# A change to a kernel

A Trainium2 kernel in raw Bass. Each change is traced through the code before it is run; then its result is given, and at the end why.

## The inputs

The reference program's inputs, by name, type and shape:

~~~text
L0_attn_x: float32 [2, 2048, 512]
L0_attn_norm_scale: float32 [512]
L0_attn_in_proj_w: float32 [512, 2312]
L0_attn_conv_weight: float32 [4, 1024]
L0_attn_conv_bias: float32 [1024]
L0_attn_A_log: float32 [8]
L0_attn_dt_bias: float32 [8]
L0_attn_D: float32 [1024]
L0_attn_out_proj_w: float32 [1024, 512]
L0_ffn_router_w: float32 [64, 512]
L0_ffn_router_bias: float32 [64]
L0_ffn_gate_w: float32 [64, 128, 512]
L0_ffn_up_w: float32 [64, 128, 512]
L0_ffn_down_w: float32 [64, 512, 128]
L0_ffn_sh_gate_w: float32 [2, 512, 512]
L0_ffn_sh_up_w: float32 [2, 512, 512]
L0_ffn_sh_down_w: float32 [2, 512, 512]
~~~

## The kernel

This version passes the check below. Parts that the changes do not touch are left out, as marked.

~~~python
from contextlib import ExitStack
import concourse.bass as bass
from concourse import mybir
ALU = mybir.AluOpType
ACT = mybir.ActivationFunctionType
F32 = mybir.dt.float32
F32R = mybir.dt.float32r
BF16 = mybir.dt.bfloat16
U32 = mybir.dt.uint32
AX_X = mybir.AxisListType.X
P = 128
BATCH, SEQ, D = 2, 2048, 512
# ... lines 13 to 16 left out
ROW = D + 2 * K + 1
# ... lines 18 to 24 left out
TR = BR // P
BS = 256
NS = T // BS
TS = BS // P
# ... lines 29 to 35 left out
EU = 3
# ... lines 37 to 46 left out
DI, NH, DS, CONV = 1024, 8, 128, 4
HP = DI // NH
CI = DI // P
BM = 256
NM = T // BM
TM = BM // P
XM = 3
LO_AT = 32
CR = LO_AT + NH
PROJ = 2 * DI + NH + 2 * DS
SPLIT_COL = NH + 6 * P
# ... lines 58 to 62 left out
def is_(n, value):
    return isinstance(n, int) and n == value
def wait(engine, sem, value):
    if not is_(value, 0):
        engine.wait_ge(sem, value)
def wait_apart(c, ne, *waits):
    waits = [(sem, value if isinstance(value, int) else ne.to_reg(value)) for sem, value in waits if not is_(value, 0)]
# ... lines 70 to 74 left out
class Region:
    def __init__(self, nc, tag, first):
        self.nc, self.tag, self.next = nc, tag, first
    def __call__(self, name, shape, dt=F32, like=None, past=0):
# ... lines 79 to 83 left out
        at = self.next
        self.next += (size + 31) // 32 * 32
        return self.nc.alloc_sbuf_tensor_at(f"{self.tag}_{name}", shape, dt, offset=at)
# ... lines 87 to 98 left out
def make_constants(nc, c, pool):
    built = c.built
    g = nc.gpsimd
    g.memset(c.ones[:], 1.0).then_inc(built, 1)
    g.memset(c.ident[:], 0.0).then_inc(built, 1)
# ... lines 104 to 107 left out
    g.memset(c.picks[:], 0.0).then_inc(built, 1)
# ... lines 109 to 111 left out
    g.affine_select(out=c.ident[:], in_=c.ident[:], compare_op=ALU.not_equal, fill=1.0, base=0,
                    pattern=[[-1, P]], channel_multiplier=1).then_inc(built, 1)
    g.affine_select(out=c.upto[:], in_=c.ones[:], compare_op=ALU.is_ge, fill=0.0, base=0,
                    pattern=[[1, P]], channel_multiplier=-1).then_inc(built, 1)
    g.affine_select(out=c.before[:], in_=c.ones[:], compare_op=ALU.is_ge, fill=0.0, base=-1,
# ... lines 117 to 119 left out
    g.affine_select(out=c.picks[:], in_=c.picks[:], compare_op=ALU.not_equal, fill=1.0, base=0,
# ... lines 121 to 124 left out
    g.affine_select(out=c.picks[:], in_=c.picks[:], compare_op=ALU.not_equal, fill=1.0, base=-LO_AT,
# ... lines 126 to 132 left out
    g.tensor_copy(c.ones_bf[:], c.ones[:]).then_inc(built, 1)
# ... lines 134 to 136 left out
def ffn(nc, tag, c, sems, src, acc, xg, turned, shw, routw, routb, ew, first_token, clear_slots, merge_all, prior=None):
# ... lines 138 to 146 left out
    with ExitStack() as ctx:
# ... lines 148 to 154 left out
        sb = Region(nc, tag, c.first_byte)
        w_hi, w_lo = sb("w_hi", [P, SHW], F32R), sb("w_lo", [P, SHW], F32R)
        w_at, gap = c.first_byte, LINE - 64
        sb = Region(nc, tag, c.first_byte + SHARED_AT)
        hts_hi, hts_lo = [None, None], [None, None]
        hts_hi[0], hts_lo[0] = sb("hts_hi0", [P, KD, BS], F32R, w_at, gap), sb("hts_lo0", [P, KD, BS], F32R, w_at, gap)
        sb = Region(nc, tag, c.first_byte + HS_AT)
# ... lines 162 to 188 left out
        rows = [ex(f"rows{u}", [P, ROW]) for u in range(EU)]
# ... lines 190 to 237 left out
        norms = lambda at: at // TS + 1 if at < TR else at // TR + 2
# ... lines 239 to 271 left out
        def sync(sp):
# ... lines 273 to 277 left out
            def load_pair(q):
# ... lines 279 to 287 left out
                sp.dma_start(rows[u][:], xg_q[q]).then_inc(rows_loaded[u], 16)
# ... lines 289 to 313 left out
            def load_router():
                sp.dma_start(r_raw, routw.rearrange("p (k e) -> p k e", k=KD)).then_inc(small_loaded, 16)
                sp.dma_start(rbias[:], routb.to_broadcast([P, E])).then_inc(small_loaded, 16)
# ... lines 317 to 379 left out
        def gpsimd(pool):
            g_ = nc.gpsimd
            def inv_std(r):
                for at, n in [(0, TS), (TS, TS)] if r == 0 else [(r * TR, TR)]:
                    pool.wait_ge(var_ready, norms(at))
                    g_.tensor_tensor(rstd[:, at:at + n], var_eps[:, at:at + n], c.neg_half[:, 0:n],
                                     ALU.pow).then_inc(rstd_ready, 1)
            def send_rows(r, first, count):
                if first == 0:
                    wait_apart(c, g_, (slots_cleared, 16 if clear_slots else 0), (slot_ready, r + 1))
                for at in range(first, first + count):
                    j = at // K
                    g_.indirect_dma_start(
                        out=xg, out_offset=bass.IndirectOffsetOnAxis(ap=slot_now[r % HR][:, at:at + 1], axis=0),
                        in_=hr[r % HR][:, j, :], in_offset=None, bounds_check=SLOTS - 1,
                        oob_is_err=False).then_inc(rows_sent[r % HR], 16)
            def clear_acc(i):
                first = (NR + 1) * BS
                n = (2 * HALF - first) // (CLEARS * P)
                at = first + i * n * P
                pool.dma_start(acc[at:at + n * P, :].rearrange("(p a) d -> p a d", p=P),
                               zeros[:, 0:D].unsqueeze(1).to_broadcast([P, n, D])).then_inc(acc_cleared, 16)
# ... lines 402 to 412 left out
            def merge(first, rows, done):
                pool.dma_start(acc[first:first + rows, :], acc[HALF + first:HALF + first + rows, :], accum_op=ALU.add,
# ... lines 415 to 417 left out
            def program():
# ... lines 419 to 422 left out
                if clear_slots:
                    n = SLOTS // P
                    pool.wait_ge(w_lo_done, PIECES)
                    pool.dma_start(xg.rearrange("(p a) d -> p (a d)", p=P).rearrange("p (n m) -> p n m", n=n),
                                   zeros[:, :].unsqueeze(1).to_broadcast([P, n, ROW])).then_inc(slots_cleared, 16)
# ... lines 428 to 482 left out
        def scalar(act):
            a = nc.scalar
            def split(o):
# ... lines 486 to 489 left out
                a.activation(w_hi[:, i * PIECE:(i + 1) * PIECE], stage[slot_of[o]], ACT.Copy).then_inc(w_hi_done, 1)
            def normed(b):
# ... lines 492 to 499 left out
                for j in range(TS):
                    at = b * TS + j
                    a.activation(hs[:, j, :], rows_of[:, j, :], ACT.Identity,
                                 bias=neg_mean[:, at:at + 1]).then_inc(hs_mid, 1)
                for j in range(TS):
                    at = b * TS + j
                    act.wait_ge(hs_mid, own(b) * TS - TS + j + 1)
                    a.activation(hs[:, j, :], hs[:, j, :], ACT.Identity,
                                 scale=rstd[:, at:at + 1]).then_inc(hs_ready, 1)
            def turned_s(b, half):
                act.wait_ge(ts_full, 2 * own(b) - 1 + half)
                a.activation(hts_hi[b % 2][:, 2 * half:2 * half + 2, :], turned_in(b, half)[:, :, :], ACT.Copy).then_inc(hts_hi_ready, 1)
# ... lines 512 to 516 left out
            def product_hi(i):
# ... lines 518 to 520 left out
                a.activation(act_hi[:, i % 2, :, :], prod[:, i % 2, :, :], ACT.Copy).then_inc(act_hi_ready, 1)
            def turned_r(r, k):
# ... lines 523 to 528 left out
                a.activation(htr_hi[:, k % 2, :], p_x0[:], ACT.Copy).then_inc(htr_hi_ready, 1)
            def turn_logits(r):
# ... lines 531 to 534 left out
                a.activation(logit_t[:], p_x1[:], ACT.Copy).then_inc(logit_t_ready, 1)
# ... lines 536 to 538 left out
            def rows_out(q):
                act.wait_ge(xt_full, q + 1)
                a.activation(xt[:, q % 2, :, :], p_x0[:, :].rearrange("p (k t) -> p k t", k=KD), ACT.Copy).then_inc(xt_ready, 1)
# ... lines 542 to 546 left out
            def expert_out(q):
# ... lines 548 to 550 left out
                a.activation(y[q % EY][:], p_x2[:], ACT.Copy).then_inc(y_ready, 1)
# ... lines 552 to 571 left out
            def program():
# ... lines 573 to 581 left out
                a.activation(r_both[:, :, 0, :], r_view, ACT.Copy).then_inc(r_split, 1)
# ... lines 583 to 617 left out
        def tensor(pe):
# ... lines 619 to 623 left out
            def turn_s(b, half):
# ... lines 625 to 627 left out
                for kk in range(2):
                    k = 2 * half + kk
                    for j in range(TS):
                        mm = t.matmul(turned_in(b, half)[:, kk, j * P:(j + 1) * P], hs[:, j, k * P:(k + 1) * P], c.ident[:],
# ... lines 632 to 667 left out
            def turn_r(r, k):
# ... lines 669 to 671 left out
                for j in range(TR):
                    mm = t.matmul(p_x0[:, j * P:(j + 1) * P], hr[r % HR][:, j, k * P:(k + 1) * P], c.ident[:],
# ... lines 674 to 701 left out
            def turn_rows(q):
                pe.wait_ge(rows_loaded[q % EU], 16 * (q // EU + 1))
                wait(pe, xt_ready, q)
                for k in range(KD):
                    mm = t.matmul(p_x0[:, k * P:(k + 1) * P], rows[q % EU][:, k * P:(k + 1) * P], c.ident[:],
# ... lines 707 to 718 left out
            def turn_prod(q):
                pe.wait_ge(eprod_ready, q + 1)
                wait(pe, pt_ready, q)
                t.matmul(p_x1[:, 2 * F:2 * F + P], eprod[:, q % 2, :], c.ident[:],
# ... lines 723 to 795 left out
        def vector(dve):
# ... lines 797 to 826 left out
            def norm_apply(r):
# ... lines 828 to 830 left out
                for j in range(TR):
                    at = r * TR + j
                    v.tensor_scalar(hr[u][:, j, 0:D], xr[:, j, :], mv[:, at, 0:1], rstd[:, at:at + 1],
# ... lines 834 to 839 left out
            def choose_best(r):
# ... lines 841 to 845 left out
                v.tensor_tensor(biased[:], p_logit, rbias[:].unsqueeze(1).to_broadcast([P, TR, E]), ALU.add)
                link(v.tensor_reduce(top_logit[:], p_logit, AX_X, ALU.max))
                v.tensor_tensor(expo[:], p_logit, top_logit[:].unsqueeze(2).to_broadcast([P, TR, E]),
# ... lines 849 to 856 left out
            def mark_chosen(r):
                link(v.tensor_tensor(
                    onehot[:].rearrange("p j k e -> p (j k) e"),
                    c.expert_no[:].unsqueeze(1).to_broadcast([P, TR * K, E]),
                    choice[:].rearrange("p j k -> p (j k)").unsqueeze(2).to_broadcast([P, TR * K, E]),
                    ALU.is_equal))
                with nc.allow_low_precision(reason="a sum of zeros and at most one 1"):
                    v.tensor_reduce(chosen[:], onehot[:].rearrange("p j k e -> p j e k"), AX_X,
                                    ALU.add).then_inc(chosen_ready, 1)
            def assign_slots(r):
# ... lines 867 to 871 left out
                link(v.tensor_tensor(picked[:], onehot[:], place[:].unsqueeze(2).to_broadcast([P, TR, K, E]), ALU.mult))
# ... lines 873 to 877 left out
            def assign_weights(r):
                u = r % HR
                dve.wait_ge(expo_ready, r + 1)
                link(v.tensor_tensor(picked[:], onehot[:], expo[:].unsqueeze(2).to_broadcast([P, TR, K, E]), ALU.mult))
# ... lines 882 to 884 left out
                v.tensor_tensor(hr[u][:, :, R_WEIGHT:R_WEIGHT + K], weight[:],
                                wsum[:].unsqueeze(2).to_broadcast([P, TR, K]), ALU.mult).then_inc(slot_ready, 1)
# ... lines 887 to 909 left out
            def know(q):
                u = q % EU
                token = rows[u][:, R_TOKEN:R_TOKEN + 1]
# ... lines 913 to 915 left out
                link(v.scalar_tensor_tensor(hit[:], rows[u][:, R_SLOT:R_SLOT + K], c.slot_no[:, q:q + 1],
                                            rows[u][:, R_WEIGHT:R_WEIGHT + K], ALU.is_equal, ALU.mult))
# ... lines 918 to 1013 left out
            return part
        f.sp, f.pool, f.act, f.pe, f.dve = (
            sync(nc.sync), gpsimd(nc.gpsimd), scalar(nc.scalar), tensor(nc.tensor), vector(nc.vector))
        f.up_full, f.down_done, f.acc_ready, f.added, f.ts_full, f.act_hi_ready, f.y_full = (
            up_full, down_done, acc_ready, added, ts_full, act_hi_ready, y_full)
        f.TURNED = 2 * own(NS - 1)
        f.BEFORE_LAST_ADDED, f.ALL_ADDED = block_added[NS - 2], ALL_ADDED
        return f
def mamba(nc, c, s, src, dst, ins, prior):
    src_b = src[0:T, :].rearrange("(b j p) d -> b p j d", p=P, j=TM)
    odd_b = src[HALF:HALF + T, :].rearrange("(b j p) d -> b p j d", p=P, j=TM)
    dst_b = dst.rearrange("(b j p) d -> b p j d", p=P, j=TM)
    DT0, B0, C0, SSM0, GATE0 = 0, NH, NH + DS, NH + 2 * DS, NH + 2 * DS + DI
    OUTC = 1024
    IN_PIECES, OUT_PIECES = len(IN_WIDTHS), CI * D // OUTC
    N_PIECES = IN_PIECES + OUT_PIECES
    B_PIECES = (PROJ - SPLIT_COL) // (2 * P)
    STAGES = 4
    SLOT_OF = [0, 1, 2, 3, 0, 1, 2, 3, 2, 0, 1, 0, 1, 0]
    UPFRONT = IN_PIECES - 1
    SSM_PIECE, GATE_PIECE = 2, 2 + CI // 2
    HALO = CONV - 1
    CLEARED = len([name for name in prior.sems if name not in OWN])
    JOBS = 5 + 2 * CI
    J_DT, J_C, J_B, J_TOK, J_CUM = 0, 1, 2, 3, 6
    J_SSM = [4, 5, 7, 8, 9, 10, 11, 12]
    J_GATE = list(range(13, 21))
    IN_X, IN_Y = [J_GATE[2], J_GATE[3]], [None, J_GATE[4]]
    RING = [job for job in range(JOBS) if job not in IN_X + IN_Y]
    with ExitStack() as ctx:
        def ps(name, shape, dt=F32):
            return ctx.enter_context(nc.psum_tensor(f"m_{name}", shape, dt))
        def sem(name):
            return s(f"m_{name}")
        sb = Region(nc, "m", c.first_byte + ROUTED_AT)
        w_at, gap = c.first_byte, LINE - 64
        wi_a = (sb("wi_a_hi", [P, KD, SPLIT_COL - NH], F32R, w_at), sb("wi_a_lo", [P, KD, SPLIT_COL - NH], F32R, w_at))
        w_dt = sb("w_dt", [P, KD, CR], F32R)
        h, bt = sb("h", [P, TM, D]), sb("bt", [P, BM])
        ht_hi, ht_lo = sb("ht_hi", [P, KD, BM], F32R, w_at, gap), sb("ht_lo", [P, KD, BM], F32R, w_at, gap)
        sb.next += (w_at - sb.next) % LINE
        both, x = Region(nc, "m", sb.next), [None] * XM
        stage = [sb("stage0", [P, KD * 2 * P]), sb("stage1", [P, KD * 2 * P])]
        y_hi, y_lo = [both("y_hi0", [P, CI, P], F32R)], [both("y_lo0", [P, CI, P], F32R)]
        nscale, convw, convb, dskip = sb("nscale", [P, KD]), sb("convw", [P, CI, CONV]), sb("convb", [P, CI]), sb("dskip", [P, CI])
        dtb, a_neg = sb("dtb", [P, NH]), sb("a_neg", [P, NH])
# ... lines 1060 to 1078 stand in the diff
        wi_b_hi = sb("wi_b_hi", [P, B_PIECES, KD, 2 * P], F32R)
        wo_hi = sb("wo_hi", [P, CI, D], F32R)
        both = Region(nc, "m", sb.next)
        gate = sb("gate", [P, CI, BM])
        y_hi.append(both("y_hi1", [P, CI, P], F32R))
        y_lo.append(both("y_lo1", [P, CI, P], F32R))
        wi_b = wi_b_hi, sb("wi_b_lo", [P, B_PIECES, KD, 2 * P], F32R)
        wo_lo = sb("wo_lo", [P, CI, D], F32R)
        xt = sb("xt", [P, CI, BM])
        sb = Region(nc, "m", c.first_byte + SHARED_AT)
        both = Region(nc, "m", sb.next)
        ssm = sb("ssm", [P, CI, HALO + BM])
        stage += [both("stage2", [P, KD * 2 * P]), both("stage3", [P, KD * 2 * P])]
        sb = Region(nc, "m", c.first_byte + HS_AT)
        x[2], x[1] = sb("x2", [P, TM, D]), sb("x1", [P, TM, D])
        cdec_both = sb("cdec", [P, TM, NH, P])
        decay_both = sb("decay", [P, TM, NH, P])
        cdec, decay = [cdec_both[:, j, :, :] for j in range(TM)], [decay_both[:, j, :, :] for j in range(TM)]
        xdt_both = sb("xdt", [P, TM, NH, HP])
        xdt = [xdt_both[:, j, :, :] for j in range(TM)]
        xs, state = sb("xs", [P, NH, HP]), sb("state", [P, NH, HP])
        def wi(first, n):
            if first == DT0:
                return w_dt[:, :, 0:NH], w_dt[:, :, LO_AT:CR]
            if first < SPLIT_COL:
                return [part[:, :, first - NH:first - NH + n] for part in wi_a]
            i, at = divmod(first - SPLIT_COL, 2 * P)
            return [part[:, i, :, at:at + n] for part in wi_b]
        p_x, p_y, p_cr, p_ab = (ps(name, [P, 2, 512]) for name in ("p_x", "p_y", "p_cr", "p_ab"))
        def ab_of(job):
            for bank, jobs in ((p_x, IN_X), (p_y, IN_Y)):
                if job in jobs:
                    return bank[:, jobs.index(job), :]
            return p_ab[:, RING.index(job) % 2, :]
        heads = lambda t: t[:, :, :].rearrange("p b (h q) -> p (b h) q", q=P)
        wide = lambda t: t[:, :, :].rearrange("p b (h q) -> p (b h) q", q=BM)
        HH = NH // 2
        flat = lambda t: t[:, :, :].rearrange("p a b -> p (a b)")
        piece_loaded = [sem(f"piece_loaded{i}") for i in range(STAGES)]
        small_loaded, w_hi_done, w_lo_done = sem("small_loaded"), sem("w_hi_done"), sem("w_lo_done")
        a_exp, set_up, gap_set = sem("a_exp"), sem("set_up"), sem("gap_set")
        x_loaded, x_stored = [sem(f"x_loaded{u}") for u in range(XM)], [sem(f"x_stored{u}") for u in range(XM)]
        x_added, odd_loaded = [sem(f"x_added{u}") for u in range(XM)], sem("odd_loaded")
        var_ready, inv_ready, h_ready = sem("var_ready"), sem("inv_ready"), sem("h_ready")
        t_full, ht_hi_ready, ht_ready = sem("t_full"), sem("ht_hi_ready"), sem("ht_ready")
        ab_full, ab_free, cb_full, cb_ready = sem("ab_full"), sem("ab_free"), sem("cb_full"), sem("cb_ready")
        nabs_ready, soft_ready, la_ready = sem("nabs_ready"), sem("soft_ready"), sem("la_ready")
        soft_exp = sem("soft_exp")
        pick_ready, cum_t_ready, cum_hi_ready, cum_lo_ready = (
            sem("pick_ready"), sem("cum_t_ready"), sem("cum_hi_ready"), sem("cum_lo_ready"))
# ... lines 1129 to 1139 left out
        def piece(i):
            at = stage[SLOT_OF[i]]
            if i < IN_PIECES:
                first, n = sum(IN_WIDTHS[:i]), IN_WIDTHS[i]
                hi, lo = wi(first, n)
                return ins["winp"][:, KD * first:KD * (first + n)], KD * n, [
                    (at[:, k * n:(k + 1) * n], hi[:, k, :], lo[:, k, :], nscale[:, k:k + 1]) for k in range(KD)]
            cols = slice((i - IN_PIECES) * OUTC, (i - IN_PIECES + 1) * OUTC)
            return ins["wout"][:, cols], OUTC, [(at[:, 0:OUTC], flat(wo_hi)[:, cols], flat(wo_lo)[:, cols], None)]
# ... lines 1149 to 1151 left out
        def sync(sp):
# ... lines 1153 to 1159 left out
            def early():
# ... lines 1161 to 1164 left out
                sp.dma_start(dtb[:], ins["dtb"].to_broadcast([P, NH])).then_inc(small_loaded, 16)
                sp.dma_start(a_neg[:], ins["alog"].to_broadcast([P, NH])).then_inc(small_loaded, 16)
# ... lines 1167 to 1193 left out
        def gpsimd(pool):
# ... lines 1195 to 1211 left out
            def block_(n):
                def decay_state(j):
                    pool.wait_ge(etot_ready, n * TM + j + 1)
                    pool.wait_ge(state_ready, n * TM + j + 1)
                    g.tensor_tensor(state_dec[:], state[:], etot[:, j, :].unsqueeze(2).to_broadcast([P, NH, HP]),
                                    ALU.mult).then_inc(state_dec_ready, 1)
                def decay_inputs(j):
# ... lines 1219 to 1221 left out
                    g.tensor_tensor(xs[:], xdt[j][:], to_end[:, j, :].unsqueeze(2).to_broadcast([P, NH, HP]),
                                    ALU.mult).then_inc(xs_ready, 1)
                decay_state(0)
                for i in range(2):
                    pool.wait_ge(cdec_exp, n * 2 + i + 1)
                    part = cdec_both[:, :, i * HH:(i + 1) * HH, :]
                    g.tensor_tensor(part, part, ct[:, :].rearrange("p (j t) -> p j t", j=TM).unsqueeze(2).to_broadcast(
                        [P, TM, HH, P]), ALU.mult).then_inc(cdec_ready, 1)
                if n + 2 < NM:
                    add_odd(n + 2)
                if not is_(n, NM - 1):
                    inv_std(n + 1)
                else:
                    phase.follow.pool.early()
                decay_inputs(0)
                if not is_(n, NM - 1):
                    decay_inputs(1)
                    decay_state(1)
            def first():
                pool.wait_ge(x_loaded[0], 16)
                pool.wait_ge(odd_loaded, 16)
            def early():
                inv_std(0)
            def program():
                add_odd(1)
                for n in range(NM):
                    if n == 4:
                        clear_prior()
                    block_(n)
            part = Names()
            part.first, part.early, part.program = first, early, program
            return part
        def scalar(act):
            a = nc.scalar
            def split(i):
                act.wait_ge(piece_loaded[SLOT_OF[i]], 16 * uses(i))
                for at, hi, _, scale in piece(i)[2]:
                    ins_ = a.activation(hi, at, ACT.Identity if scale is not None else ACT.Copy,
                                        **({"scale": scale} if scale is not None else {}))
                ins_.then_inc(w_hi_done, 1)
            def turned(n):
                for r in range(2):
                    act.wait_ge(t_full, n * 2 + r + 1)
                    a.activation(ht_hi[:, 2 * r:2 * r + 2, :], p_cr[:, r, :].rearrange("p (k t) -> p k t", k=2),
                                 ACT.Copy).then_inc(ht_hi_ready, 1)
            def copy_job(n, job, out, rows=P):
                act.wait_ge(ab_full, n * JOBS + job + 1)
                cols = out.free_size()
                part = ab_of(job)[0:rows, 0:cols]
                a.activation(out, part if len(out.shape) == 2 else part.rearrange("p (j q) -> p j q", j=out.shape[1]),
# ... lines 1272 to 1278 stand in the diff
            def tokens_out(n):
                wait(act, s_full, n * TM)
                copy_job(n, J_TOK, tok[:, :])
            def softplus(n):
                act.wait_ge(nabs_ready, n + 1)
                a.activation(nabs[:], nabs[:], ACT.Exp).then_inc(soft_exp, 1)
                act.wait_ge(soft_exp, n + 1)
                a.activation(nabs[:], nabs[:], ACT.Ln, bias=c.ones[:, 0:1]).then_inc(soft_ready, 1)
            def block_(n):
                def ssm_job(m):
                    act.wait_ge(ab_full, n * JOBS + J_SSM[m] + 1)
                    if m == 0:
                        act.wait_ge(halo_ready, n + 1)
                        wait(act, y_ready, n * TM)
                    a.activation(xt[:, m, :], ab_of(J_SSM[m])[:, 0:BM], ACT.Identity,
                                 bias=convb[:, m:m + 1], scale=convw[:, m, HALO:CONV]).then_inc(tap_ready, 1)
                    a.activation(ssm[:, m, HALO:], ab_of(J_SSM[m])[:, 0:BM], ACT.Copy).then_inc(ab_free, 1)
                    if is_(n, 0) and UPFRONT + m < N_PIECES:
                        split(UPFRONT + m)
                ssm_job(0)
                ssm_job(1)
                wait(act, diff_ready, n * (TM * NH))
                act.wait_ge(ab_full, n * JOBS + J_CUM + 1)
                wait(act, cum_lo_ready, n)
                a.activation(cum_t[:], ab_of(J_CUM)[0:NH, BM:2 * BM], ACT.Copy).then_inc(cum_t_ready, 1)
                copy_job(n, J_CUM, cum[:, :, :, :].rearrange("p a j h -> p (a j h)"))
                act.wait_ge(cum_t_ready, n + 1)
                wait(act, cr_full, n * TM)
                a.activation(cum_rows[0:NH, :], cum_t[:], ACT.Copy).then_inc(cum_hi_ready, 1)
                wait_apart(c, a, (ab_free, n * JOBS + J_CUM + 1), (state_dec_ready, n * TM))
                a.activation(etot[:, 0, :], cum[:, 1, 0, :], ACT.Exp, bias=c.cut[:, n:n + 1]).then_inc(etot_ready, 1)
                a.activation(etot[:, 1, :], cum[:, 1, 1, :], ACT.Exp).then_inc(etot_ready, 1)
                act.wait_ge(to_end_ready, n + 1)
                a.activation(to_end[:], to_end[:], ACT.Exp).then_inc(ends_ready, 1)
                ssm_job(2)
                def carried(i):
                    wait_apart(c, a, (cr_full, n * 2 + i + 1), (y_full, n * TM))
                    for j in range(TM):
                        bias = {"bias": c.cut[:, n:n + 1]} if j == 0 else {}
                        ins_ = a.activation(cdec[j][:, i * HH:(i + 1) * HH, :], wide(p_cr)[:, :, j * P:(j + 1) * P],
                                            ACT.Exp, **bias)
                    ins_.then_inc(cdec_exp, 1)
                def within(i):
                    act.wait_ge(diff_ready, (n * 2 + i) * NH + NH)
                    part = decay_both[:, :, i * HH:(i + 1) * HH, :]
                    a.activation(part, part, ACT.Exp).then_inc(decay_exp, 1)
# ... lines 1325 to 1328 left out
                def gate_job(m):
                    if m == 0:
                        wait(act, out_full, n * TM)
                    copy_job(n, J_GATE[m], gate[:, m, :])
# ... lines 1333 to 1344 left out
                for m in range(2, 6):
                    gate_job(m)
                silu_half(1)
                for m in range(6, CI):
                    gate_job(m)
                if is_(n, NM - 1):
                    act.wait_ge(cleared, CLEARED)
                    phase.follow.act.early(0)
                act.wait_ge(ab_free, n * JOBS + J_GATE[7] + 1)
                a.activation(gate[:], gate[:], ACT.Silu).then_inc(gate_ready, 1)
                if not is_(n, NM - 1):
                    turned(n + 1)
                    head(n + 1)
                else:
                    phase.follow.act.early(1)
                for j in range(TM):
                    more = j == 1 and n + 1 < NM
                    if more:
                        tokens_out(n + 1)
                    act.wait_ge(y_gated, n * TM + j + 1)
                    if j == 0 and n > 0:
                        act.wait_ge(out_full, n * TM - 1)
                    a.activation(y_hi[j][:], xt[:, :, j * P:(j + 1) * P], ACT.Copy).then_inc(y_hi_ready, 1)
                    if more:
                        softplus(n + 1)
                if is_(n, NM - 1):
                    phase.follow.act.early(2)
            def early(u):
                if u == 0:
                    act.wait_ge(small_loaded, 96)
                    a.activation(a_neg[:], a_neg[:], ACT.Exp).then_inc(a_exp, 1)
                    a.activation(w_dt[:, :, NH:LO_AT], c.ones[:, 0:LO_AT - NH].unsqueeze(1).to_broadcast([P, KD, LO_AT - NH]),
                                 ACT.Copy, scale=0.0).then_inc(gap_set, 1)
                    split(0)
                    split(1)
                    split(2)
                if u == 1:
                    split(3)
                    freed(0)
                    split(4)
                    split(5)
                if u == 2:
                    freed(1)
                    split(6)
                    split(7)
                if u == 3:
# ... lines 1391 to 1399 stand in the diff
                head(0)
                tokens_out(0)
                softplus(0)
                act.wait_ge(prior.down_done, NS * UN)
                act.wait_ge(prior.added, prior.BEFORE_LAST_ADDED)
                for n in range(NM):
                    block_(n)
            part = Names()
            part.early, part.program = early, program
            return part
        def tensor(pe):
            t = nc.tensor
            def three(out, l_hi, l_lo, r_hi_, r_lo_, first, last):
                t.matmul(out, l_hi, r_hi_, start=first, stop=False)
                t.matmul(out, l_hi, r_lo_, start=False, stop=False)
                return t.matmul(out, l_lo, r_hi_, start=False, stop=last)
            def turn(n):
                pe.wait_ge(h_ready, n * TM + TM)
                wait(pe, diff_ready, n * (TM * NH))
                for k in range(KD):
                    for j in range(TM):
                        mm = t.matmul(p_cr[:, k // 2, (k % 2) * BM + j * P:(k % 2) * BM + (j + 1) * P],
                                      h[:, j, k * P:(k + 1) * P], c.ident[:], is_transpose=True,
                                      start=True, stop=True)
                    if k % 2:
                        mm.then_inc(t_full, 1)
            def ab(n, job):
                if job in IN_X:
                    wait(pe, out_ready, n * TM)
                elif job in IN_Y:
                    wait(pe, y_read, n * TM)
                else:
                    at = RING.index(job)
                    before = n * JOBS + RING[at - 2] - (JOBS if at < 2 else 0)
                    if before >= 0:
                        pe.wait_ge(ab_free, before + 1)
                return ab_of(job)
            def project_dt(n):
                if is_(n, 0):
                    pe.wait_ge(w_lo_done, 1)
                    pe.wait_ge(gap_set, 1)
                out = ab(n, J_DT)[0:CR, 0:BM]
                for k in range(KD):
                    for part in (ht_hi, ht_lo):
                        mm = t.matmul(out, w_dt[:, k, :], part[:, k, :], start=(k == 0 and part is ht_hi),
                                      stop=(k == KD - 1 and part is ht_lo))
                mm.then_inc(ab_full, 1)
            def project(n, job, col):
                if is_(n, 0):
                    pe.wait_ge(w_lo_done, (col - NH) // (2 * P) + 2)
                out = ab(n, job)[:, 0:BM]
                hi, lo = wi(col, P)
                for k in range(KD):
                    mm = three(out, hi[:, k, :], lo[:, k, :],
                               ht_hi[:, k, :], ht_lo[:, k, :], k == 0, k == KD - 1)
                mm.then_inc(ab_full, 1)
            def to_tokens(n):
                pe.wait_ge(ab_free, n * JOBS + J_B + 1)
# ... lines 1458 to 1464 stand in the diff
                mm.then_inc(ab_full, 1)
            def cumulate(n):
                pe.wait_ge(la_ready, n + 1)
                out = ab(n, J_CUM)
                for i, m in enumerate((c.upto, c.ones)):
# ... lines 1470 to 1476 stand in the diff
                    pe.wait_ge(prior.acc_ready, NS * TS)
                wait(pe, y_read, n * TM)
                for j in range(TM):
                    tokens = slice(j * P, (j + 1) * P)
                    mm = t.matmul(p_y[:, 0, tokens], bt[:, tokens], ct[:, tokens], start=True, stop=True)
                mm.then_inc(cb_full, 1)
            def spread(n, i):
                if i == 0:
                    pe.wait_ge(state_ready, n * TM + 1)
                    pe.wait_ge(pick_ready, 1)
                    pe.wait_ge(cum_lo_ready, n + 1)
                else:
# ... lines 1489 to 1495 stand in the diff
                pe.wait_ge(xt_ready, n * 2 + 2)
                if j == 0:
                    wait(pe, out_ready, n * TM)
                    pe.wait_ge(ab_free, n * JOBS + J_GATE[3] + 1)
                else:
                    pe.wait_ge(xdt_half, n + 1)
                for m in range(CI):
                    if j == 1 and m == CI // 2:
                        pe.wait_ge(xdt_ready, n * TM + 1)
                    mm = t.matmul(heads(p_x)[:, m, :], xt[:, m, j * P:(j + 1) * P], c.ident[:],
                                  is_transpose=True, start=True, stop=True)
                mm.then_inc(xtr_full, 1)
            def y_product(n, j):
                pe.wait_ge(xdt_ready, n * TM + j + 1)
                pe.wait_ge(decay_ready, n * TM + j + 1)
                pe.wait_ge(cdec_ready, n * 2 + 2)
                pe.wait_ge(state_ready, n * TM + j + 1)
                if j == 0:
                    pe.wait_ge(ab_free, n * JOBS + J_GATE[4] + 1)
                    pe.wait_ge(cb_ready, n + 1)
                wait(pe, y_read, n * TM + j)
                for hd in range(NH):
                    out = heads(p_y)[:, hd, :]
                    t.matmul(out, xdt[j][:, hd, :], decay[j][:, hd, :], start=True, stop=False)
                    mm = t.matmul(out, state[:, hd, :], cdec[j][:, hd, :], start=False, stop=True)
                mm.then_inc(y_full, 1)
            def state_product(n, j):
                pe.wait_ge(xs_ready, n * TM + j + 1)
                if is_(n, NM - 1) and j == 0:
                    pe.wait_ge(diff_ready, (n * TM + TM) * NH)
                elif j == 0:
                    pe.wait_ge(ht_ready, (n + 1) * 2 + 2)
                else:
                    pe.wait_ge(state_ready, n * TM + j + 1)
                for b in range(2):
                    mm = t.matmul(p_cr[:, b, :], btok[:, j, :],
                                  xs[:, :, :].rearrange("p h q -> p (h q)")[:, b * 512:(b + 1) * 512],
                                  start=True, stop=True)
                mm.then_inc(s_full, 1)
            def out_product(n, j):
                pe.wait_ge(y_ready, n * TM + j + 1)
                if is_(n, 0):
                    pe.wait_ge(w_lo_done, N_PIECES)
                if j == 0:
                    pe.wait_ge(xdt_ready, n * TM + TM)
# ... lines 1541 to 1549 left out
            def block_(n):
# ... lines 1551 to 1556 left out
                if not is_(n, 0):
# ... lines 1558 to 1568 left out
                if not is_(n, NM - 1):
# ... lines 1570 to 1573 left out
                if not is_(n, NM - 1):
# ... lines 1575 to 1596 left out
        def vector(dve):
# ... lines 1598 to 1603 left out
            def split(i):
                dve.wait_ge(w_hi_done, i + 1)
                for at, hi, lo, scale in piece(i)[2]:
                    if scale is not None:
                        ins_ = v.scalar_tensor_tensor(lo, at, scale, hi.bitcast(F32), ALU.mult, ALU.subtract)
                    else:
                        ins_ = v.tensor_tensor(lo, at, hi.bitcast(F32), ALU.subtract)
                ins_.then_inc(w_lo_done, 1)
            def norm_stats(n):
# ... lines 1613 to 1619 left out
                for j in range(TM):
                    ins_ = v.bn_stats(stats[:, j, :], x[u][:, j, :])
                link(ins_)
                for j in range(TM):
                    ins_ = v.bn_aggr(mv[:, j, :], stats[:, j, :])
                link(ins_)
# ... lines 1626 to 1637 left out
            def norm_rest(n):
                u = n % XM
                dve.wait_ge(h_ready, n * TM + TM)
                for j in range(TM):
                    ins_ = v.tensor_scalar(x[u][:, j, :], x[u][:, j, :], one_inv[:, j:j + 1], mean_inv[:, j:j + 1],
                                           ALU.mult, ALU.subtract)
                link(ins_)
            def turned(n):
                for r in range(2):
                    dve.wait_ge(ht_hi_ready, n * 2 + r + 1)
                    v.tensor_tensor(ht_lo[:, 2 * r:2 * r + 2, :], p_cr[:, r, :].rearrange("p (k t) -> p k t", k=2),
                                    ht_hi[:, 2 * r:2 * r + 2, :].bitcast(F32), ALU.subtract).then_inc(ht_ready, 1)
            def time_steps(n):
                dve.wait_ge(ab_free, n * JOBS + J_TOK + 1)
                link(v.tensor_tensor(dtv[:], dtraw.rearrange("p (j h) -> p j h", j=TM),
                                     dtb[:].unsqueeze(1).to_broadcast([P, TM, NH]), ALU.add))
                v.scalar_tensor_tensor(nabs[:], dtv[:], -1.0, dtv[:], ALU.mult, ALU.min).then_inc(nabs_ready, 1)
            def decay_steps(n):
                dve.wait_ge(soft_ready, n + 1)
                dve.wait_ge(cr_full, n * TM)
                link(v.scalar_tensor_tensor(dt[:], dtv[:], 0.0, nabs[:], ALU.max, ALU.add))
                v.tensor_tensor(la[:], dt[:], a_neg[:].unsqueeze(1).to_broadcast([P, TM, NH]),
# ... lines 1660 to 1664 left out
            def cum_lo(n):
                dve.wait_ge(cum_hi_ready, n + 1)
                v.tensor_tensor(cum_rows[LO_AT:CR, :], cum_t[:], cum_rows[0:NH, :].bitcast(F32),
                                ALU.subtract).then_inc(cum_lo_ready, 1)
            def mask_cb(n):
                dve.wait_ge(cb_full, n + 1)
                v.tensor_tensor(cb[:], p_y[:, 0, 0:TM * P].rearrange("p (j t) -> p j t", j=TM),
                                c.upto[:].unsqueeze(1).to_broadcast([P, TM, P]), ALU.mult).then_inc(cb_ready, 1)
            def differences(n, i):
                dve.wait_ge(cdec_exp, n * 2 + i + 1)
                dve.wait_ge(y_full, n * TM)
                for at in range(HH):
                    hd = i * HH + at
                    for j in range(TM):
                        v.tensor_scalar(decay[j][:, hd, :], wide(p_cr)[:, at, j * P:(j + 1) * P], cum[:, 0, j, hd:hd + 1],
                                        0.0, ALU.subtract, ALU.min).then_inc(diff_ready, 1)
            def by_cb(n, j):
                dve.wait_ge(cb_ready, n + 1)
                dve.wait_ge(decay_exp, n * 2 + 2)
                v.tensor_tensor(decay[j][:], decay[j][:], cb[:, j, :].unsqueeze(1).to_broadcast([P, NH, P]),
                                ALU.mult).then_inc(decay_ready, 1)
            def convolve(n, m):
                dve.wait_ge(ab_free, n * JOBS + J_SSM[m] + 1)
                for i in range(HALO):
                    ins_ = v.scalar_tensor_tensor(xt[:, m, :], ssm[:, m, i:i + BM], convw[:, m, i:i + 1],
                                                  xt[:, m, :], ALU.mult, ALU.add)
                    if i < HALO - 1:
                        link(ins_)
                ins_.then_inc(conv_ready, 1)
                if is_(n, 0) and UPFRONT + m < N_PIECES:
                    split(UPFRONT + m)
            def times_dt(n, j):
                dve.wait_ge(xtr_full, n * TM + j + 1)
                if is_(n, 0):
# ... lines 1699 to 1702 left out
                for part in parts:
                    ins_ = v.tensor_tensor(xdt[j][:, part, :], heads(p_x)[:, part, :],
                                           dt[:, j, part].unsqueeze(2).to_broadcast([P, NH // len(parts), HP]), ALU.mult)
                    if j == 0 and part.start == 0:
                        ins_.then_inc(xdt_half, 1)
                ins_.then_inc(xdt_ready, 1)
            def skip_part(n, j):
                tokens = slice(j * P, (j + 1) * P)
                dve.wait_ge(y_full, n * TM + j + 1)
                for m in range(CI):
                    ins_ = v.scalar_tensor_tensor(xt[:, m, tokens], xt[:, m, tokens], dskip[:, m:m + 1],
                                                  heads(p_y)[:, m, :], ALU.mult, ALU.add)
                ins_.then_inc(y_read, 1)
# ... lines 1716 to 1724 left out
            def add_state(n, j):
                dve.wait_ge(s_full, n * TM + j + 1)
                dve.wait_ge(state_dec_ready, n * TM + j + 1)
                v.tensor_tensor(state[:], state_dec[:], heads(p_cr), ALU.add).then_inc(state_ready, 1)
# ... lines 1729 to 1752 left out
            def program():
# ... lines 1754 to 1760 left out
                for n in range(NM):
# ... lines 1762 to 1785 left out
                    by_cb(n, 1)
                    if more:
                        dve.wait_ge(conv_ready, n * CI + CI)
                        v.tensor_scalar(ssm[:, :, 0:HALO], ssm[:, :, BM:BM + HALO], c.keep[:, n + 1:n + 2], None,
                                        ALU.mult).then_inc(halo_ready, 1)
                        norm_apply(n + 1)
                    times_dt(n, 0)
                    if more:
                        turned(n + 1)
                    times_dt(n, 1)
                    if more:
                        norm_rest(n + 1)
                    skip_part(n, 0)
                    if more:
                        add_state(n, 0)
                        gated(n, 0)
                    else:
                        add_state(n, 0)
                        phase.follow.dve.early(1)
                        gated(n, 0)
                    halves(n, 0)
                    skip_part(n, 1)
                    gated(n, 1)
                    if more:
                        time_steps(n + 1)
                        add_state(n, 1)
                    halves(n, 1)
                    if more:
                        decay_steps(n + 1)
                    else:
                        phase.follow.dve.early(2)
                add_out(NM - 1, 0)
                add_out(NM - 1, 1)
            part = Names()
            part.early, part.program = early, program
            return part
        phase.sp, phase.pool, phase.act, phase.pe, phase.dve = (
            sync(nc.sync), gpsimd(nc.gpsimd), scalar(nc.scalar), tensor(nc.tensor), vector(nc.vector))
        phase.ab_full, phase.ab_free, phase.y_full, phase.y_read, phase.out_full, phase.out_ready, phase.x_stored = (
            ab_full, ab_free, y_full, y_read, out_full, out_ready, x_stored)
        phase.JOBS, phase.EARLY_USED = JOBS, (NM - 1) * JOBS + J_SSM[3] + 1
        phase.LAST_STORED = 16 * len(range((NM - 1) % XM, NM, XM))
        return phase
def build(nc, ins, out):
    with ExitStack() as ctx:
# ... lines 1831 to 1837 stand in the diff
        c.fold, c.token_no = sb("fold", [P, E]), sb("token_no", [P, TILES])
        c.slot_no, c.spare_row = sb("slot_no", [P, PAIRS]), sb("spare_row", [P, 1])
        c.picks = sb("picks", [P, NH])
        c.first_byte = (nc.sbuf_base + 31) // 32 * 32
        after_ffn = nc.dram_tensor("after_ffn", (2 * HALF, D), F32).ap()
        after_mamba = nc.dram_tensor("after_mamba", (T, D), F32).ap()
        turned = nc.dram_tensor("turned_rows", (NS, P, 2, KD * BS), F32).ap()
        xg = nc.dram_tensor("slot_rows", (SLOTS, ROW), F32).ap()
        weights = (ins["shw"], ins["routw"], ins["routb"], ins["ew"])
        s = lambda name: ctx.enter_context(nc.semaphore(name))
        c.built, c.BUILT = s("constants_built"), 21
        with Phase(nc) as s:
            first = ffn(nc, "a", c, s, ins["x"], after_ffn, xg, turned, *weights, 0, True, False)
            state_space = first.follow = mamba(nc, c, s, after_ffn, after_mamba, ins, first)
            own = {name: s(f"{name}_b") for name in OWN}
            second = state_space.follow = ffn(nc, "b", c, lambda name: own.get(name, first.sems[name]), after_mamba, out,
                                              xg, turned, *weights, T, False, True, state_space)
            parts = first, state_space, second
            with nc.Block() as block:
                @block.sync
                def _(sp):
                    for part in parts:
                        part.sp.program()
                @block.gpsimd
                def _(pool):
                    make_constants(nc, c, pool)
                    for part in parts:
                        part.pool.program()
                @block.scalar
                def _(act):
                    for part in parts:
                        part.act.program()
                @block.tensor
                def _(pe):
                    for part in parts:
                        part.pe.program()
                @block.vector
                def _(dve):
                    for part in parts:
                        part.dve.program()
def layouts(np, inputs):
    g = {k: np.asarray(v) for k, v in inputs.items()}
    def by_slice(w, n):
        return w.reshape(n, P, -1).transpose(1, 0, 2).reshape(P, -1)
    gate = g["L0_ffn_sh_gate_w"].reshape(FS, D).T
    up = g["L0_ffn_sh_up_w"].reshape(FS, D).T
# ... lines 1884 to 1922 left out
~~~

## The check

Each version is built for the chip and then run in the instruction-level simulator with its race detector on. The run must end, and the outputs must be finite and agree with the reference within bounds. A version can fail by a data race, a semaphore race, a deadlock, NaN or inf, wrong values, a read of memory that it has not written, or a refusal by the build. The simulator fills memory that was never written with NaN and refuses most reads of bytes that still belong to an earlier tile. The race detector takes semaphore waits and drains, with what follows from them, as order. Queue order serves between TensorE's matmuls and transposes, except in the row-tile case below; on another engine it does not order a compute instruction's write after an earlier compute instruction's read, whatever the distance. It also counts as data races, when nothing orders them, two engines on one PSUM bank and 32-partition quadrant, reads included; two matmuls from different row tiles of one tiling mode into one bank and quadrant; and two Pool instructions in which different Q7 cores both read or both write the same 16 partitions, the cores being counted from each operand's start partition. A wait on an engine's compute instruction covers its earlier compute instructions. Most reads of SBUF or PSUM bytes last written under another tensor's name are refused, padding included.

## Change 1, to the kernel above

~~~diff
--- before.py
+++ after.py
@@ -1060,19 +1060,20 @@
         assert sb.next <= prior.pairs_end
         x[0], ct = sb("x0", [P, TM, D]), sb("ct", [P, BM])
         early = sb.next
-        dtt = sb("dtt", [CR, BM])
+        dtt = sb("dtt", [P, BM])
         cum_t = Region(nc, "m", early)("cum_t", [NH, BM])
         tok = sb("tok", [P, TM * P + TM * NH])
         btok = tok[:, 0:TM * P].rearrange("p (j n) -> p j n", j=TM)
         dtraw = tok[:, TM * P:]
-        dtv, nabs, dt, la = sb("dtv", [P, TM, NH]), sb("nabs", [P, TM, NH]), sb("dt", [P, TM, NH]), sb("la", [P, TM, NH])
+        dtv, nabs, dt = sb("dtv", [P, TM, NH]), sb("nabs", [P, TM, NH]), sb("dt", [P, TM, NH])
+        la = c.la_ones[:, 0:TM * NH].rearrange("p (j h) -> p j h", j=TM)
         stats, mv = sb("stats", [P, TM, 6]), sb("mv", [P, TM, 2])
         var2, inv2 = sb("var2", [P, 2, TM]), sb("inv2", [P, 2, TM])
         one_inv, mean_inv = sb("one_inv", [P, TM]), sb("mean_inv", [P, TM])
-        cum_rows = sb("cum_rows", [CR, BM], F32R)
+        cum_rows = sb("cum_rows", [P, BM], F32R)
         cb = sb("cb", [P, TM, P])
         cum = sb("cum", [P, 2, TM, NH])
-        pick = sb("pick", [CR, NH], F32R)
+        pick = sb("pick", [P, NH], F32R)
         to_end, etot = sb("to_end", [P, TM, NH]), sb("etot", [P, TM, NH])
         state_dec = sb("state_dec", [P, NH, HP])
         sb = Region(nc, "m", c.first_byte)
@@ -1272,7 +1273,9 @@
                              ACT.Copy).then_inc(ab_free, 1)
             def head(n):
                 wait(act, cum_lo_ready, n)
-                copy_job(n, J_DT, dtt[:, :], CR)
+                if is_(n, 0):
+                    act.wait_ge(gap_set, 2)
+                copy_job(n, J_DT, dtt[0:CR, :], CR)
                 wait(act, cdec_ready, n * TM)
                 copy_job(n, J_C, ct[:, :])
                 copy_job(n, J_B, bt[:, :])
@@ -1391,9 +1394,11 @@
                     turned(0)
                     freed(2)
                     split(8)
-                    a.activation(cum_rows[:].rearrange("p (j t) -> p j t", j=TM),
-                                 c.ones[0:CR, :].unsqueeze(1).to_broadcast([CR, TM, P]), ACT.Copy, scale=0.0)
-                    a.activation(pick[:], c.picks[0:CR, :], ACT.Copy).then_inc(pick_ready, 1)
+                    for rows in (cum_rows, dtt):
+                        ins_ = a.activation(rows[:].rearrange("p (j t) -> p j t", j=TM),
+                                            c.ones[:, :].unsqueeze(1).to_broadcast([P, TM, P]), ACT.Copy, scale=0.0)
+                    ins_.then_inc(gap_set, 1)
+                    a.activation(pick[:], c.picks[:], ACT.Copy).then_inc(pick_ready, 1)
             def freed(u):
                 act.wait_ge(prior.up_full, (NS - 1) * UN + u + 1)
             def program():
@@ -1458,7 +1463,7 @@
                 out = ab(n, J_TOK)
                 for j in range(TM):
                     at = TM * P + j * NH
-                    t.matmul(out[:, at:at + NH], dtt[:, j * P:(j + 1) * P], c.picks[0:CR, :], start=True, stop=True)
+                    t.matmul(out[:, at:at + NH], dtt[:, j * P:(j + 1) * P], c.picks[:], start=True, stop=True)
                 for j in range(TM):
                     mm = t.matmul(out[:, j * P:(j + 1) * P], bt[:, j * P:(j + 1) * P], c.ident[:],
                                   is_transpose=True, start=True, stop=True)
@@ -1470,7 +1475,8 @@
                     t.matmul(out[:, i * TM * NH:(i + 1) * TM * NH], m[:],
                              la[:, :, :].rearrange("p j h -> p (j h)"), start=True, stop=True)
                 for j in range(TM):
-                    mm = t.matmul(out[0:NH, BM + j * P:BM + (j + 1) * P], la[:, j, :], c.upto[:], start=True, stop=True)
+                    mm = t.matmul(out[:, BM + j * P:BM + (j + 1) * P], c.la_ones[:, j * NH:j * NH + P], c.upto[:],
+                                  start=True, stop=True)
                 mm.then_inc(ab_full, 1)
             def b_by_c(n):
                 if n == 0:
@@ -1489,7 +1495,7 @@
                     pe.wait_ge(diff_ready, (n * 2 + i) * NH)
                 for at in range(HH):
                     hd = i * HH + at
-                    mm = t.matmul(wide(p_cr)[:, at, :], pick[:, hd:hd + 1].to_broadcast([CR, P]),
+                    mm = t.matmul(wide(p_cr)[:, at, :], pick[:, hd:hd + 1].to_broadcast([P, P]),
                                   cum_rows[:, :], start=True, stop=True)
                 mm.then_inc(cr_full, 1)
             def x_to_tokens(n, j):
@@ -1831,7 +1837,9 @@
         def sb(name, shape, dt=F32):
             return ctx.enter_context(nc.sbuf_tensor(name, shape, dt))
         c = Names()
-        c.ones, c.ident, c.upto = sb("ones", [P, P]), sb("ident", [P, P]), sb("upto", [P, P])
+        c.la_ones = sb("la_ones", [P, TM * NH + P])
+        c.ones = c.la_ones[:, TM * NH:]
+        c.ident, c.upto = sb("ident", [P, P]), sb("upto", [P, P])
         c.before, c.ones_bf = sb("before", [P, P], BF16), sb("ones_bf", [P, P], BF16)
         c.expert_no, c.neg_half = sb("expert_no", [P, E]), sb("neg_half", [P, 8])
         c.keep, c.cut = sb("keep", [P, NM + 1]), sb("cut", [P, NM])
~~~

### Trace

**Step 1. Inventory of the diff.**
- Allocation in `mamba`: `dtt`, `cum_rows`, `pick` go from 40 (`CR`) to 128 partitions, with unchanged bytes per partition. `la` leaves the region (64 B) and becomes columns 0..15 of `c.la_ones`.
- `head`: at n = 0 ACT waits `gap_set` 2, and the copy targets `dtt[0:CR, :]`.
- `early(3)`: zeroes all of `cum_rows` and `dtt`, adds an increment of `gap_set`, and copies all of `c.picks` to `pick`.
- `to_tokens`: contraction over 128 rows of `dtt` and `c.picks`.
- `cumulate`: stationary operand is `c.la_ones[:, j*8 : j*8+128]`, output all 128 partitions, columns 256..511 of the bank.
- `spread`: contraction over 128 rows of `pick` and `cum_rows`.
- `build`: `la_ones` is `[P, 144]`, and `c.ones` is a view of columns 16..143.

**Step 2. Is `c.ones` as a view usable everywhere printed?** Uses are `c.ones[:]`, `c.ones[:, :].unsqueeze(1)`, `c.ones[:, 0:1]`, `c.ones[:, 0:LO_AT - NH].unsqueeze(1)`, and `m[:]` in `cumulate`. Slicing a slice is already done in this kernel (`cdec[j][:, i * HH:...]`, `decay[j][:]`). `TM` and `NH` are module names, so `TM * NH + P` = 144 evaluates in `build`. `g.memset(c.ones[:], 1.0)` writes columns 16..143 only, leaving the first 16 to the writer of `la`.

**Step 3. Are all stationary columns in `cumulate` written?** For j = 0 the slice is 0..127: `la` 0..15 and ones 16..127. For j = 1 it is 8..135: `la[:,1]` in 8..15 and ones 16..135. The maximum 135 is below 144. `decay_steps` writes both j halves in one instruction on `la[:]`, with PE waiting `la_ready` n+1. The ones come from the Pool memset; PE already used `m = c.ones` just above in the same function. The bytes bear one tensor name, `la_ones`, so the different-name rule does not apply.

**Step 4. Values from `cumulate`.** Output row r is the sum over partitions of column r of the slice times `c.upto`. Rows 0..7 are columns j*8..j*8+7, which is `la[:, j, :]`, exactly as before. Rows 8..127 hold finite sums that nobody reads: ACT reads `ab_of(J_CUM)[0:NH, BM:2 * BM]`. The two other outputs use columns 0..31, disjoint from 256..511. Each matmul has start and stop, with no open accumulation, so clearing the bank's bits loses nothing. The output is 128 fp32 columns in one bank. The bank × quadrants 1..3 were already written by the `i` matmuls, so `ab(n, J_CUM)`'s `ab_free` wait covers them.

**Step 5. Rewriting `la` under readers?** At block n DVE writes it after `dve.wait_ge(cr_full, n * TM)`. For n = 1 that is 2, reached when both `spread(0, i)` completed. `spread(0, 0)` waited `cum_lo_ready` 1, which follows `cum_t_ready`, which follows the `ab_full` of `cumulate(0)`. The new j = 1 and j = 0 reads belong to that same instruction group. At n = 7 the wait is 14 and the chain is the same. Other users of `c.ones` touch bytes from column 16 on, so no overlap arises with the DVE write.

**Step 6. `dtt` rows 40..127.** Could PE read unwritten memory there? `early(3)` writes 128 rows × 256 columns: the view `[P, 2, 128]` has the same shape as the broadcast ones. Then `head(0)` writes rows 0..39. `to_tokens` waits `ab_free` for J_B, incremented by ACT after the `dtt` copy; a wait on an engine's compute instruction covers its earlier compute instructions. Rows 8..31 come from the zeroed gap of `w_dt` (`gap_set` 1). Rows 40..127 are 0 × 1 = 0, and `c.picks` is zeroed over all partitions by `g.memset(c.picks[:], 0.0)`, with ones only at h and 32+h. So the added products are zeros.

**Step 7. The alias of `cum_t` with `dtt`.** `cum_t` starts at `early`, the same 1024 bytes, partitions 0..7. Does it leave bytes under a foreign name for the wider read? In block n `cum_t` is written after `to_tokens(n)`; then `head(n+1)` writes rows 0..39 as `dtt` before `to_tokens(n+1)`. Rows 40..127 are never touched by `cum_t`, and retain the name `dtt` and the zero. The head's `wait(act, cum_lo_ready, n)` orders the last `cum_t` read by DVE before that write.

**Step 8. `gap_set`.** Increments: 1 in `early(0)`, 1 in `early(3)`, both on ACT, total 2. PE waits 1 once; ACT waits 2 in `head(0)`. Can ACT's own wait hang? `program` calls `head(0)`, while `early(3)` also produces `pick_ready` and `turned(0)`, which `project_dt` needs to run. The calling line is left out, but without an earlier call `head(0)` could not have passed before. The wait closes the write-after-write on `dtt` between the zeroing and the copy. PE's wait for 1 cannot be met by the second increment alone, as the ACT queue is strict FIFO.

**Step 9. `cum_rows` and `pick`.** Zeroing covers all 128 rows; the data later goes to rows 0..7 (ACT) and 32..39 (DVE). The ACT rewrite now also comes after the wait on `gap_set` 2. `spread` waits `pick_ready` 1 and `cum_lo_ready`. `pick[:, hd:hd+1].to_broadcast([P, P])` is 128 × 128, moving 128 × 256, contraction equal on both sides. Rows 40..127 give 0 × 0. Both operands stay F32R, written by ACT.

**Step 10. Is the `dtt` memory free at `early(3)`?** This is the earlier write: before, `dtt` was first written at `head(0)`. The bytes lie between `ct` and `tok`; `cum_rows`, about 2.4 KB further in the same region, was already zeroed at this same point, and statistics tensors between are written by DVE around then. `freed(2)` precedes it. The first FFN's layout and its last readers there are left out, so this rests on neighbouring writes rather than a direct line. Rows 40..127 of `cum_rows` add partitions at the same offsets and moment.

**Step 11. Space.** Constants grow by 64 B, so `first_byte` rises by 64; tensors after `la` in its region fall back by 64. Fixed region offsets move together. The total cannot be formed from the printed lines. Overlays against the second FFN shift by 64 B for the tensors after `la`, with the unseen layout deciding.

**Step 12. Row tiles.** The 40-row and 128-row contractions in one bank (`to_tokens`) become all 128-row ones, which removes differing row shapes rather than adding any.

**Step 13. Weighing.** No printed line gives a fault. The riskiest access is the earlier zeroing of `dtt`; against its own later copy it is closed by `act.wait_ge(gap_set, 2)`, against the previous phase only by the like treatment of `cum_rows`. A race there or a space refusal remains possible but unsupported. The forecast is a pass.

Verdict before the run: it passes the check (chance of passing: 82 in 100).

### Result

The version passed the check. It also gave the right result on a Trainium2 chip.

## Why change 1 passed

A near version failed with a data race:

~~~text
RaceCondition: Single-core race (core 0)
WRITE(m_dtt_135) without proper synchronization with prior op WRITE(m_dtt_135) which is Activation instruction #357, but this WRITE is only synchronized with Activation instructions through #351.
Prior Instruction I-3987 : ACT Activation out=[dt.float32@m_dtt_135_set:[[256, 128], [1, 256]]] in=[dt.float32@la_ones_set+16:[[144, 128], [0, 2], [1, 128]], 0, 0, 0] func=ActivationFunctionType.Copy 
Current Instruction I-3990 : ACT Activation wait:S[m_ab_full]>=1 out=[dt.float32@m_dtt_135_set:[[256, 40], [1, 256]]] in=[dt.float32@m_p_ab_set:[[1024, 40], [1, 256]], 0, 1, 0] func=ActivationFunctionType.Copy  update:S[m_ab_free]++1
~~~

From that version to this one:

~~~diff
--- before.py
+++ after.py
@@ -1274,4 +1274,6 @@
             def head(n):
                 wait(act, cum_lo_ready, n)
+                if is_(n, 0):
+                    act.wait_ge(gap_set, 2)
                 copy_job(n, J_DT, dtt[0:CR, :], CR)
                 wait(act, cdec_ready, n * TM)
@@ -1394,6 +1396,7 @@
                     split(8)
                     for rows in (cum_rows, dtt):
-                        a.activation(rows[:].rearrange("p (j t) -> p j t", j=TM),
-                                     c.ones[:, :].unsqueeze(1).to_broadcast([P, TM, P]), ACT.Copy, scale=0.0)
+                        ins_ = a.activation(rows[:].rearrange("p (j t) -> p j t", j=TM),
+                                            c.ones[:, :].unsqueeze(1).to_broadcast([P, TM, P]), ACT.Copy, scale=0.0)
+                    ins_.then_inc(gap_set, 1)
                     a.activation(pick[:], c.picks[:], ACT.Copy).then_inc(pick_ready, 1)
             def freed(u):
~~~

The easiest place to break was `dtt`. Widening its contraction to 128 rows means that rows 40..127 must be written too; `early(3)` zeroes the whole tensor for this, and `head(0)` then writes rows 0..39 again. Both writes are ACT instructions on the same bytes.

The near version's message names this pair. I-3987 is the zeroing (256 columns on 128 partitions, read from `la_ones`). I-3990 is the `copy_job` of `J_DT` on 40 partitions. I-3990 waits only for `m_ab_full` at 1. It was ordered with ACT through #351, while the zeroing is #357. No wait leading to that `ab_full` reached the zeroing: `project_dt` waits for `gap_set` 1, which `early(0)` already gives.

The differing lines attach `ins_.then_inc(gap_set, 1)` to the `dtt` zeroing and put `act.wait_ge(gap_set, 2)` before the copy. The count reaches 2 only with both increments. The rule, that ACT queue order alone does not order two overlapping writes, comes from the message.

`cum_rows` already had cover: its later ACT write follows `act.wait_ge(cum_t_ready, n + 1)`, a wait on a later ACT instruction.

The other widened operands hold defined values. `la` and the ones fill the `la_ones` columns read, `pick` copies all of `c.picks`, and the extra `cumulate` rows are not read, since ACT takes `[0:NH, BM:2 * BM]`.

The trace in hindsight. Step 8 decided it: it counted `gap_set` to 2 and named the write-after-write on `dtt` that the wait closes, the near version's pair. Step 13 rightly called it the riskiest access.

One number is off. Step 10 says `cum_rows` is "about 2.4 KB further"; the padded sizes from `dtt` give 1024 + 1088 + 192 + 64 + 5 × 32 = 2528 bytes, about 2.5 KB.

Step 9 names only the new wait for the ACT rewrite of `cum_rows`; the wait on `cum_t_ready` covered it before. Its closing phrase that both operands are "written by ACT" is also false for `cum_rows`: DVE writes rows 32..39 in `cum_lo`, as the step itself says earlier.

Steps 8, 10 and 11 rested partly on left-out lines: where `early(3)` is called, the first FFN's last readers of the `dtt` bytes, and the space total with the overlays. The pass settles these for this version, and the chip gave the right result.

To carry over. When a tensor is zeroed in full and part of it is then overwritten by the same ScalarE queue, check that a wait before the second write covers the zeroing's completion; a wait met by an earlier increment of the same semaphore does not.
